# A change to a kernel

A Trainium2 kernel in raw Bass. Each change is traced through the code before it is run; then its result is given, and at the end why.

## The inputs

From the reference program:

~~~python
kernel_name = 'mk_adj_resnorm_d1_adj_r2_04b736'
_drawn_inputs = setup_inputs
def setup_inputs(seed: int=0):
    np.random.seed(seed)
    _w = jnp.asarray
    def _rec_inputs():
        import jax
        import jax.numpy as jnp
        _gk = jax.random.key(seed)
        x = 7.22e-05 + 1 * jax.random.normal(jax.random.fold_in(_gk, 1), (16, 512, 256), jnp.float32)
        _w = (1.0 + jnp.arange(512, dtype=jnp.float32)) ** (-0.5)
        _w = _w / _w.mean()
        _pij = jnp.clip(0.00390625 * _w[:, None] * _w[None, :], 0.0, 1.0)
        _a = jax.random.uniform(jax.random.fold_in(_gk, 2), (512, 512)) < _pij
        _a = jnp.logical_or(_a, jnp.swapaxes(_a, -1, -2))
        _a = jnp.logical_or(_a, jnp.eye(512, dtype=bool))
        _af = _a.astype(jnp.float32)
        _af = _af * jax.random.uniform(jax.random.fold_in(_gk, 3), (512, 512), jnp.float32, 0.05, 0.00390622)
        adj = _af
        return (x, adj)
    x, adj = _rec_inputs()
    def _L0_gnn_setup():
        import jax, jax.numpy as jnp
        import numpy as np
        B, N, D, T = (64, 128, 256, 3)
        def _lin(v, W, b):
            return jnp.einsum('...i,oi->...o', v, W) + b
        key = jax.random.key(seed)
        ks = jax.random.split(key, 12)
        s2 = 1.0 / np.sqrt(2 * D)
        s1 = 1.0 / np.sqrt(D)
        return {'x': jax.random.normal(ks[0], (B, N, D), jnp.float32), 'in_mat': jax.random.uniform(ks[1], (N, N), jnp.float32) / N, 'out_mat': jax.random.uniform(ks[2], (N, N), jnp.float32) / N, 'w3_w': jax.random.normal(ks[3], (D, 2 * D), jnp.float32) * s2, 'w3_b': jnp.zeros((D,), jnp.float32), 'u3_w': jax.random.normal(ks[4], (D, D), jnp.float32) * s1, 'u3_b': jnp.zeros((D,), jnp.float32), 'w4_w': jax.random.normal(ks[5], (D, 2 * D), jnp.float32) * s2, 'w4_b': jnp.zeros((D,), jnp.float32), 'w5_w': jax.random.normal(ks[6], (D, 2 * D), jnp.float32) * s2, 'w5_b': jnp.zeros((D,), jnp.float32), 'u5_w': jax.random.normal(ks[7], (D, D), jnp.float32) * s1, 'u5_b': jnp.zeros((D,), jnp.float32)}
    _L0_gnn_all = _L0_gnn_setup()
    _L0_gnn_in = {k: v for k, v in _L0_gnn_all.items() if k in ('w3_w', 'w3_b', 'u3_w', 'u3_b', 'w4_w', 'w4_b', 'w5_w', 'w5_b', 'u5_w', 'u5_b')}
    del _L0_gnn_all
    return {'x': x, 'adj': adj, 'L0_gnn_w3_w': _L0_gnn_in['w3_w'], 'L0_gnn_w3_b': _L0_gnn_in['w3_b'], 'L0_gnn_u3_w': _L0_gnn_in['u3_w'], 'L0_gnn_u3_b': _L0_gnn_in['u3_b'], 'L0_gnn_w4_w': _L0_gnn_in['w4_w'], 'L0_gnn_w4_b': _L0_gnn_in['w4_b'], 'L0_gnn_w5_w': _L0_gnn_in['w5_w'], 'L0_gnn_w5_b': _L0_gnn_in['w5_b'], 'L0_gnn_u5_w': _L0_gnn_in['u5_w'], 'L0_gnn_u5_b': _L0_gnn_in['u5_b']}
def setup_inputs(seed=0):
    import zlib
    import numpy as np
    out = dict(_drawn_inputs(seed))
    spreads = {'L0_gnn_w3_b': (0.0, 0.462),
     'L0_gnn_u3_b': (0.0, 0.409),
     'L0_gnn_w4_b': (0.0, 0.8),
     'L0_gnn_w5_b': (0.0, 0.1),
     'L0_gnn_u5_b': (0.0, 0.1)}
    factors = {'L0_gnn_w3_w': 3.969, 'L0_gnn_w4_w': 8.0}
    for name, (base, spread) in spreads.items():
        noise = np.random.default_rng([zlib.crc32(name.encode()), seed]).standard_normal(out[name].shape)
        drawn = base * np.exp(spread * noise) if base else spread * noise
        out[name] = jnp.asarray(drawn.astype(out[name].dtype))
    for name, factor in factors.items():
        out[name] = (out[name] * factor).astype(out[name].dtype)
    return out
~~~

## The kernel

This version passes the check below.

~~~python
from contextlib import ExitStack
import concourse.bass as bass
from concourse import mybir
def gated_graph_steps_kernel(nc: bass.Bass, x, adj, w3_w, w3_b, u3_w, u3_b, w4_w, w4_b,
                             w5_w, w5_b, u5_w, u5_b, out):
    F32 = mybir.dt.float32
    F32R = mybir.dt.float32r
    ALU = mybir.AluOpType
    ACT = mybir.ActivationFunctionType
    P = 128
    B, N, D = x.shape
    STEPS = 3
    SLOTS = 2
    PAIRS = B // SLOTS
    UNITS = STEPS * SLOTS
    NT = N // P
    DT = D // P
    HALVES = 2
    EPS = 1e-5
    WARM_UPS = 14
    LAST_STEP = UNITS - SLOTS
    NORMALISED_IN = (1, 2)
    QUAD = 32
    QUADS = P // QUAD
    MOVES = QUADS
    assert NT == QUADS and DT == HALVES and N == 512 and PAIRS >= 3
    def half(p, k, j):
        return 2 * UNITS * p + (2 * k + j + 1)
    def part(p, s, j):
        return 2 * SLOTS * p + (2 * s + j + 1)
    def once(p, s):
        return SLOTS * p + (s + 1)
    def summed(p, s, t):
        return SLOTS * NT * p + (NT * s + t + 1)
    def stored(p):
        return 16 * (p + 1)
    def moved(p, k):
        return 16 * MOVES * STEPS * p + 16 * MOVES * (k // SLOTS + 1)
    def x_moved(p):
        return 16 * MOVES * (p + 1)
    ctx = ExitStack()
    with ctx:
        def sb(name, shape, dt=F32):
            return ctx.enter_context(nc.sbuf_tensor(name, shape, dt))
        def sem(name):
            return ctx.enter_context(nc.semaphore(name))
        adjT_hi = sb("adjT_hi", [P, NT, N], F32R)
        adjT_lo = sb("adjT_lo", [P, NT, N], F32R)
        WEIGHTS = ("u3", "w4", "w3", "w5", "u5")
        wT_hi = {w: sb(f"{w}T_hi", [P, DT, D], F32R) for w in WEIGHTS}
        wT_lo = {w: sb(f"{w}T_lo", [P, DT, D], F32R) for w in WEIGHTS}
        BIASES = ("w3", "w4", "w5", "u3", "u5")
        bias_in = sb("bias_in", [P, len(BIASES), DT])
        bias = sb("bias", [P, 3, DT])
        ident = sb("ident", [P, P])
        minus_half = sb("minus_half", [P, NT])
        table_scratch = sb("table_scratch", [P, 1])
        x_in = [sb(f"x_in{s}", [P, NT, D]) for s in range(SLOTS)]
        x_mixed = [sb(f"x_mixed{s}", [P, NT, D]) for s in range(SLOTS)]
        x_res = [sb(f"x_res{s}", [P, NT, D]) for s in range(SLOTS)]
        x_blocks = [sb(f"x_blocks{s}", [P, NT * D]) for s in range(SLOTS)]
        h_blocks = [sb(f"h_blocks{s}", [P, NT * D]) for s in range(SLOTS)]
        nat = [sb(f"nat{s}", [P, NT * D]) for s in range(SLOTS)]
        nat_hi = [sb(f"nat_hi{s}", [P, NT * D], F32R) for s in range(SLOTS)]
        nat_lo = [sb(f"nat_lo{s}", [P, NT * D], F32R) for s in range(SLOTS)]
        hT = [sb(f"hT{s}", [P, DT, N]) for s in range(SLOTS)]
        hT_hi = [sb(f"hT_hi{s}", [P, DT, N], F32R) for s in range(SLOTS)]
        hT_lo = [sb(f"hT_lo{s}", [P, DT, N], F32R) for s in range(SLOTS)]
        y = [sb(f"y{s}", [P, NT, D]) for s in range(SLOTS)]
        stats = [sb(f"stats{s}", [P, NT, 6]) for s in range(SLOTS)]
        moments = [sb(f"moments{s}", [P, NT, 2]) for s in range(SLOTS)]
        var_eps = [sb(f"var_eps{s}", [P, NT]) for s in range(SLOTS)]
        rstd = [sb(f"rstd{s}", [P, NT]) for s in range(SLOTS)]
        last_stats = sb("last_stats", [P, NT, HALVES, 6])
        aT_hi = sb("aT_hi", [P, DT, N], F32R)
        aT_lo = sb("aT_lo", [P, DT, N], F32R)
        u_sb = sb("u_sb", [P, DT, N])
        r_sb = sb("r_sb", [P, DT, N])
        z_sb = sb("z_sb", [P, DT, N])
        v_sb = sb("v_sb", [P, DT, N])
        rh = sb("rh", [P, DT, N])
        rh_hi = sb("rh_hi", [P, DT, N], F32R)
        rh_lo = sb("rh_lo", [P, DT, N], F32R)
        change = sb("change", [P, DT, N])
        old_product = x_mixed[1][:, :, :].rearrange("p (d t) i -> p d (t i)", d=DT)
        adj_in = sb("adj_in", [P, NT, N])
        w_in = {"w3": v_sb, "w4": r_sb, "w5": z_sb,
                "u3": change[:, 0, :].rearrange("p (t d) -> p t d", t=DT),
                "u5": change[:, 1, :].rearrange("p (t d) -> p t d", t=DT)}
        w_sum = {"w4": rh[:, 0, :].rearrange("p (t d) -> p t d", t=DT),
                 "w3": rh[:, 1, :].rearrange("p (t d) -> p t d", t=DT),
                 "w5": u_sb[:, 0, :].rearrange("p (t d) -> p t d", t=DT)}
        w_nat = {**w_sum, "u3": w_in["u3"], "u5": w_in["u5"]}
        banks = [ctx.enter_context(nc.psum_tensor(f"bank{i}", [P, N], F32)) for i in range(8)]
        u_bank, ra_bank, z_bank, v_bank = banks[0:2], banks[2:4], banks[4:6], banks[6:8]
        PREP = [("adj", 0, 4), ("adj", 1, 5), ("adj", 2, 6), ("adj", 3, 7),
                ("u3", 0, 4), ("w4", 0, 5), ("w3", 0, 6), ("w5", 0, 7), ("u5", 0, 4)]
        SPLIT = {what: q + 1 for q, (what, i, bank) in enumerate(PREP)}
        x_loaded = [sem(f"x_loaded{s}") for s in range(SLOTS)]
        x_mixed_loaded = [sem(f"x_mixed_loaded{s}") for s in range(SLOTS)]
        x_kept = [sem(f"x_kept{s}") for s in range(SLOTS)]
        hT_moved = [sem(f"hT_moved{s}") for s in range(SLOTS)]
        nat_moved = [sem(f"nat_moved{s}") for s in range(SLOTS)]
        y_stored = [sem(f"y_stored{s}") for s in range(SLOTS)]
        adj_loaded = [sem(f"adj_loaded{j}") for j in range(HALVES)]
        w_loaded = {w: sem(f"{w}_loaded") for w in WEIGHTS}
        bias_loaded = sem("bias_loaded")
        prep_done = sem("prep_done")
        u_done = sem("u_done")
        r_done = sem("r_done")
        z_done = sem("z_done")
        v_done = sem("v_done")
        a_done = sem("a_done")
        last_transposed = sem("last_transposed")
        prep_hi = sem("prep_hi")
        u_copied = sem("u_copied")
        r_ready = sem("r_ready")
        z_ready = sem("z_ready")
        v_ready = sem("v_ready")
        rh_hi_ready = sem("rh_hi_ready")
        h_hi_ready = sem("h_hi_ready")
        nat_hi_ready = sem("nat_hi_ready")
        a_hi_ready = sem("a_hi_ready")
        w_added = sem("w_added")
        prep_lo = sem("prep_lo")
        bias_ready = sem("bias_ready")
        r_summed = sem("r_summed")
        z_summed = sem("z_summed")
        rh_ready = sem("rh_ready")
        rh_lo_ready = sem("rh_lo_ready")
        diff_ready = sem("diff_ready")
        change_ready = sem("change_ready")
        h_ready = sem("h_ready")
        h_blocks_ready = sem("h_blocks_ready")
        x_blocks_ready = sem("x_blocks_ready")
        h_lo_ready = sem("h_lo_ready")
        nat_lo_ready = sem("nat_lo_ready")
        a_lo_ready = sem("a_lo_ready")
        moments_ready = sem("moments_ready")
        var_ready = sem("var_ready")
        y_ready = sem("y_ready")
        new_part_ready = sem("new_part_ready")
        last_y_summed = sem("last_y_summed")
        last_y_ready = sem("last_y_ready")
        scratch_ready = sem("scratch_ready")
        ident_zero = sem("ident_zero")
        ident_ready = sem("ident_ready")
        exponent_ready = sem("exponent_ready")
        y_summed = sem("y_summed")
        old_product_ready = sem("old_product_ready")
        old_part_ready = sem("old_part_ready")
        rstd_ready = sem("rstd_ready")
        x_rows = x.rearrange("b (t p) d -> b p t d", p=P)
        x_mixed_rows = x.rearrange("b (p t) d -> b p t d", p=P)
        out_rows = out.rearrange("b (t p) d -> b p t d", p=P)
        HALF = NT * D // HALVES
        def flat_half(t, j):
            return t[:, j * HALF:(j + 1) * HALF]
        def by_quads(t, j):
            return t[:, :].rearrange("p (c a i) -> p a c i", a=QUADS, i=QUAD)[:, 2 * j:2 * j + 2]
        def nat_half(t, j):
            return t[:, :].rearrange("p (a c i) -> p a c i", a=QUADS, i=QUAD)[:, 2 * j:2 * j + 2]
        def residual_rows(s, t):
            h_rows = nat[s][:, :].rearrange("p (a t d i) -> p t d a i", a=QUADS, t=NT, d=DT)
            x_row, y_row = (n[s][:, t, :].rearrange("p (d a i) -> p d a i", d=DT, a=QUADS)
                            for n in (x_res, y))
            return y_row, h_rows[:, t], x_row
        def flat(t):
            return t[:, :, :].rearrange("p t d -> p (t d)")
        block = ctx.enter_context(nc.Block())
        @block.sync
        def _(sp):
            def move_h(p, k):
                s = k % SLOTS
                sp.wait_ge(h_blocks_ready, half(p, k, 1))
                for a in range(QUADS):
                    sp.dma_start(nat[s][:, a * D:(a + 1) * D],
                                 h_blocks[s][a * QUAD:(a + 1) * QUAD, :].rearrange("j (b x) -> j b x", b=QUADS)
                                 ).then_inc(nat_moved[s], 16)
            def move_x(p, s):
                sp.wait_ge(x_blocks_ready, part(p, s, 1))
                for q in range(QUADS):
                    sp.dma_start(hT[s][:, :, q * P:(q + 1) * P],
                                 x_blocks[s][q * QUAD:(q + 1) * QUAD, :].rearrange("i (a d n) -> i a d n",
                                                                                  a=QUADS, d=DT)
                                 ).then_inc(hT_moved[s], 16)
            adj_rows = adj.rearrange("(t p) m -> p t m", p=P)
            columns = N // HALVES
            sp.dma_start(adj_in[:, :, 0:columns], adj_rows[:, :, 0:columns]).then_inc(adj_loaded[0], 16)
            sp.dma_start(x_in[0][:, :, :], x_rows[0]).then_inc(x_loaded[0], 16)
            sp.dma_start(adj_in[:, :, columns:N], adj_rows[:, :, columns:N]).then_inc(adj_loaded[1], 16)
            sp.dma_start(x_mixed[0][:, :, :], x_mixed_rows[0]).then_inc(x_mixed_loaded[0], 16)
            for w, src in (("u3", u3_w), ("w4", w4_w)):
                sp.dma_start(w_in[w][:, :, :], src.rearrange("(t p) i -> p t i", p=P)).then_inc(w_loaded[w], 16)
            move_x(0, 0)
            sp.dma_start(x_in[1][:, :, :], x_rows[1]).then_inc(x_loaded[1], 16)
            sp.dma_start(x_mixed[1][:, :, :], x_mixed_rows[1]).then_inc(x_mixed_loaded[1], 16)
            move_x(0, 1)
            def store(p, s):
                sp.wait_ge(y_ready, once(p, s))
                sp.dma_start(out_rows[SLOTS * p + s], y[s][:, :, :]).then_inc(y_stored[s], 16)
            def pair(p, first, last):
                for k in range(UNITS - 1 if last else UNITS):
                    move_h(p, k)
                    if k == 0:
                        if not first:
                            sp.wait_ge(y_summed, summed(p - 1, 1, NT - 1))
                        for s in range(SLOTS):
                            sp.wait_ge(x_loaded[s], 16 * p + 16)
                            sp.dma_start(x_res[s][:, :, :], x_in[s][:, :, :]).then_inc(x_kept[s], 16)
                    if k >= LAST_STEP and not last:
                        move_x(p + 1, k % SLOTS)
                    if k < LAST_STEP and not last:
                        if k == 0:
                            sp.wait_ge(nat_lo_ready, half(p, 1, 1))
                            sp.wait_ge(x_blocks_ready, part(p, 1, 1))
                            for s in range(SLOTS):
                                sp.wait_ge(x_kept[s], 16 * p + 16)
                        s = k % SLOTS
                        row = SLOTS * p + (SLOTS + s)
                        if k < SLOTS:
                            sp.dma_start(x_mixed[s][:, :, :], x_mixed_rows[row]).then_inc(x_mixed_loaded[s], 16)
                        else:
                            sp.dma_start(x_in[s][:, :, :], x_rows[row]).then_inc(x_loaded[s], 16)
                    if k in NORMALISED_IN and not first:
                        store(p - 1, NORMALISED_IN.index(k))
            pair(0, True, False)
            with sp.Fori(1, PAIRS - 1) as p:
                pair(p, False, False)
            pair(PAIRS - 1, False, True)
            store(PAIRS - 1, 0)
            for i in range(HALVES):
                tiles = slice(i * NT // HALVES, (i + 1) * NT // HALVES)
                sp.wait_ge(last_y_ready, i + 1)
                sp.dma_start(out_rows[B - 1][:, tiles, :], y[1][:, tiles, :]).then_inc(y_stored[1], 16)
            sp.wait_ge(y_stored[0], stored(PAIRS))
            sp.wait_ge(y_stored[1], stored(PAIRS) + 16)
        @block.gpsimd
        def _(pool):
            nc.gpsimd.memset(table_scratch[:, :], 0.0).then_inc(scratch_ready, 1)
            for s in range(SLOTS):
                pool.sem_inc(y_stored[s], 16)
            nc.gpsimd.memset(ident[:, :], 0.0).then_inc(ident_zero, 1)
            pool.wait_ge(ident_zero, 1)
            nc.gpsimd.affine_select(out=ident[:, :], in_=ident[:, :], compare_op=ALU.not_equal, fill=1.0, base=0,
                                    pattern=[[-1, P]], channel_multiplier=1).then_inc(ident_ready, 1)
            pool.wait_ge(adj_loaded[1], 16)
            for w, src in (("w3", w3_w), ("w5", w5_w), ("u5", u5_w)):
                pool.dma_start(w_in[w][:, :, :], src.rearrange("(t p) i -> p t i", p=P)).then_inc(w_loaded[w], 16)
            for i, src in enumerate((w3_b, w4_b, w5_b, u3_b, u5_b)):
                pool.dma_start(bias_in[:, i, :], src.rearrange("(t p) -> p t", p=P),
                               allow_slow_non_contiguous=True).then_inc(bias_loaded, 16)
            nc.gpsimd.memset(minus_half[:, :], -0.5).then_inc(exponent_ready, 1)
            pool.wait_ge(exponent_ready, 1)
            def residual(p, s):
                pool.wait_ge(y_stored[s], stored(p))
                pool.wait_ge(x_kept[s], 16 * p + 16)
                pool.wait_ge(nat_moved[s], moved(p, LAST_STEP + s))
                for t in range(NT):
                    nc.gpsimd.tensor_tensor(*residual_rows(s, t), ALU.add).then_inc(y_summed, 1)
            def inverse_deviation(p, s):
                pool.wait_ge(var_ready, once(p, s))
                nc.gpsimd.tensor_tensor(rstd[s][:, :], var_eps[s][:, :], minus_half[:, :],
                                        ALU.pow).then_inc(rstd_ready, 1)
            with pool.Fori(0, PAIRS - 1) as p:
                for s in range(SLOTS):
                    inverse_deviation(p, s)
            p = PAIRS - 1
            residual(p, 0)
            for j in range(HALVES):
                pool.wait_ge(z_ready, half(p, UNITS - 1, j))
                nc.gpsimd.tensor_tensor(old_product[:, j, :], z_sb[:, j, :], hT[1][:, j, :],
                                        ALU.mult).then_inc(old_product_ready, 1)
                pool.wait_ge(old_product_ready, j + 1)
                nc.gpsimd.tensor_tensor(hT[1][:, j, :], hT[1][:, j, :], old_product[:, j, :],
                                        ALU.subtract).then_inc(old_part_ready, 1)
            for s in range(SLOTS):
                inverse_deviation(p, s)
        @block.tensor
        def _(pe):
            def product(bank, w_hi, w_lo, m_hi, m_lo, first, last):
                nc.tensor.matmul(bank[:, :], w_hi, m_hi, start=first, stop=False)
                nc.tensor.matmul(bank[:, :], w_hi, m_lo, start=False, stop=False)
                return nc.tensor.matmul(bank[:, :], w_lo, m_hi, start=False, stop=last)
            def weigh(bank, w, j, m_hi, m_lo, first=True, last=True):
                for d in range(DT):
                    cols = slice(j * P, (j + 1) * P)
                    done = product(bank, wT_hi[w][:, d, cols], wT_lo[w][:, d, cols], m_hi[:, d, :], m_lo[:, d, :],
                                   first and d == 0, last and d == DT - 1)
                return done
            def adjacency(p, k, j, first=False):
                s = k % SLOTS
                if not first:
                    pe.wait_ge(r_ready, half(p, k - 1, j))
                for t in range(NT):
                    if j == 0 and first and t % (NT // HALVES) == 0:
                        pe.wait_ge(nat_lo_ready, half(p, k, t // (NT // HALVES)))
                    elif j == 0 and t == 0:
                        pe.wait_ge(nat_lo_ready, half(p, k, 1))
                    if j == 0 and first:
                        pe.wait_ge(prep_lo, t + 1)
                    hi, lo = (n[s][:, t * D + j * P:t * D + (j + 1) * P] for n in (nat_hi, nat_lo))
                    done = product(ra_bank[j], hi, lo, adjT_hi[:, t, :], adjT_lo[:, t, :], t == 0, t == NT - 1)
                done.then_inc(a_done, 1)
            def prepare(q):
                what, i, bank = PREP[q]
                if what == "adj":
                    tiles = [adj_in[:, t, i * P:(i + 1) * P] for t in range(NT)]
                else:
                    tiles = [w_nat[what][:, t, d * P:(d + 1) * P] for d in range(DT) for t in range(DT)]
                for n, tile in enumerate(tiles):
                    done = nc.tensor.transpose(banks[bank][:, n * P:(n + 1) * P], tile, ident[:, :])
                done.then_inc(prep_done, 1)
            pe.wait_ge(ident_ready, 1)
            for _ in range(WARM_UPS):
                nc.tensor.transpose(v_bank[0][:, 0:P], ident[:, :], ident[:, :])
            for q in range(NT):
                pe.wait_ge(adj_loaded[q // (NT // HALVES)], 16)
                prepare(q)
            for j in range(HALVES):
                adjacency(0, 0, j, first=True)
            for q in range(NT, len(PREP)):
                w = PREP[q][0]
                if w in w_sum:
                    pe.wait_ge(w_added, 1 + list(w_sum).index(w))
                else:
                    pe.wait_ge(w_loaded[w], 16)
                if w == "u5":
                    pe.wait_ge(prep_lo, SPLIT["u3"])
                prepare(q)
            def pair(p, last):
                for k in range(UNITS):
                    s = k % SLOTS
                    pe.wait_ge(h_lo_ready, half(p, k, 1))
                    for j in range(HALVES):
                        weigh(u_bank[j], "u3", j, hT_hi[s], hT_lo[s]).then_inc(u_done, 1)
                    pe.wait_ge(a_lo_ready, half(p, k, 1))
                    if k == 0:
                        pe.wait_ge(prep_lo, len(PREP))
                    for j in range(HALVES):
                        weigh(ra_bank[j], "w4", j, aT_hi, aT_lo).then_inc(r_done, 1)
                    if k > 0:
                        pe.wait_ge(z_ready, half(p, k - 1, 1))
                    for j in range(HALVES):
                        weigh(z_bank[j], "w3", j, aT_hi, aT_lo).then_inc(z_done, 1)
                    if k > 0:
                        pe.wait_ge(v_ready, half(p, k - 1, 1))
                    for j in range(HALVES):
                        weigh(v_bank[j], "w5", j, aT_hi, aT_lo, last=False)
                    pe.wait_ge(rh_lo_ready, half(p, k, 1))
                    for j in range(HALVES):
                        weigh(v_bank[j], "u5", j, rh_hi, rh_lo, first=False).then_inc(v_done, 1)
                    if k < UNITS - 1 or not last:
                        for j in range(HALVES):
                            adjacency(p, k + 1, j)
                if last:
                    for j in range(HALVES):
                        pe.wait_ge(h_ready, half(p, UNITS - 1, j))
                        for t in range(NT):
                            done = nc.tensor.transpose(u_bank[j][:, t * P:(t + 1) * P],
                                                       hT[1][:, j, t * P:(t + 1) * P], ident[:, :])
                        done.then_inc(last_transposed, 1)
                else:
                    pe.wait_ge(z_ready, half(p, UNITS - 1, 1))
                    pe.wait_ge(v_ready, half(p, UNITS - 1, 1))
            with pe.Fori(0, PAIRS - 1) as p:
                pair(p, False)
            pair(PAIRS - 1, True)
        @block.scalar
        def _(act):
            def state_hi(p, k, s, j):
                nc.scalar.copy(hT_hi[s][:, j, :], hT[s][:, j, :]).then_inc(h_hi_ready, 1)
            def x_state_hi(p, s):
                act.wait_ge(hT_moved[s], x_moved(p))
                for j in range(HALVES):
                    state_hi(p, s, s, j)
            def new_rows(p, s):
                act.wait_ge(x_loaded[s], 16 * p + 16)
                for j in range(HALVES):
                    nc.scalar.copy(flat_half(nat_hi[s], j), flat_half(flat(x_in[s]), j)).then_inc(nat_hi_ready, 1)
            def a_high(p, k, j):
                act.wait_ge(a_done, half(p, k, j))
                nc.scalar.copy(aT_hi[:, j, :], ra_bank[j][:, :]).then_inc(a_hi_ready, 1)
            def load_table():
                nc.scalar.activation(table_scratch[:, :], table_scratch[:, :], ACT.Sigmoid)
            act.wait_ge(scratch_ready, 1)
            load_table()
            for q, (what, i, bank) in enumerate(PREP):
                if q == NT // HALVES:
                    new_rows(0, 0)
                if what == "u3":
                    a_high(0, 0, 0)
                    a_high(0, 0, 1)
                if what == "w4":
                    x_state_hi(0, 0)
                act.wait_ge(prep_done, q + 1)
                dst = adjT_hi[:, i, :] if what == "adj" else flat(wT_hi[what])
                nc.scalar.copy(dst, banks[bank][:, :]).then_inc(prep_hi, 1)
            act.wait_ge(prep_lo, len(PREP))
            def pair(p, last):
                def candidate(k):
                    for j in range(HALVES):
                        act.wait_ge(v_done, half(p, k, j))
                        nc.scalar.activation(v_sb[:, j, :], v_bank[j][:, :], ACT.Tanh,
                                             bias=bias[:, 2, j:j + 1]).then_inc(v_ready, 1)
                for k in range(UNITS):
                    s = k % SLOTS
                    for j in range(HALVES):
                        act.wait_ge(u_done, half(p, k, j))
                        nc.scalar.copy(u_sb[:, j, :], u_bank[j][:, :]).then_inc(u_copied, 1)
                    if 0 < k <= LAST_STEP:
                        for j in range(HALVES):
                            act.wait_ge(h_ready, half(p, k - 1, j))
                            state_hi(p, k + 1, 1 - s, j)
                    elif k == 0:
                        new_rows(p, 1)
                    elif not last:
                        new_rows(p + 1, 0)
                    for j in range(HALVES):
                        act.wait_ge(r_summed, half(p, k, j))
                        if k == 0 and j == 0:
                            act.wait_ge(bias_ready, 3)
                        nc.scalar.activation(r_sb[:, j, :], ra_bank[j][:, :], ACT.Sigmoid,
                                             bias=bias[:, 1, j:j + 1]).then_inc(r_ready, 1)
                    for j in range(HALVES):
                        act.wait_ge(rh_ready, half(p, k, j))
                        nc.scalar.copy(rh_hi[:, j, :], rh[:, j, :]).then_inc(rh_hi_ready, 1)
                    if 0 < k <= LAST_STEP:
                        act.wait_ge(nat_moved[1 - s], moved(p, k - 1))
                        for j in range(HALVES):
                            nc.scalar.copy(by_quads(nat_hi[1 - s], j),
                                           nat_half(nat[1 - s], j)).then_inc(nat_hi_ready, 1)
                    for j in range(HALVES):
                        act.wait_ge(z_summed, half(p, k, j))
                        nc.scalar.activation(z_sb[:, j, :], z_bank[j][:, :], ACT.Sigmoid,
                                             bias=bias[:, 0, j:j + 1]).then_inc(z_ready, 1)
                    if k == 0:
                        x_state_hi(p, 1)
                    if k == UNITS - 1 and not last:
                        x_state_hi(p + 1, 0)
                    candidate(k)
                    if k < UNITS - 1 or not last:
                        for j in range(HALVES):
                            a_high(p, k + 1, j)
            with act.Fori(0, PAIRS - 1) as p:
                load_table()
                pair(p, False)
            pair(PAIRS - 1, True)
        @block.vector
        def _(dve):
            def new_rows_low(p, s):
                for j in range(HALVES):
                    dve.wait_ge(nat_hi_ready, half(p, s, j))
                    nc.vector.tensor_tensor(flat_half(nat_lo[s], j), flat_half(flat(x_in[s]), j),
                                            flat_half(nat_hi[s], j), ALU.subtract).then_inc(nat_lo_ready, 1)
            def transpose_x(p, s):
                dve.wait_ge(x_mixed_loaded[s], 16 * p + 16)
                for d in range(DT):
                    nc.vector.transpose(
                        x_blocks[s][:, :].rearrange("p (a d r t) -> p d a t r", a=QUADS, d=DT, t=NT)[:, d],
                        x_mixed[s][:, :, :].rearrange("p t (d i a) -> p d a t i", d=DT, a=QUADS)[:, d],
                    ).then_inc(x_blocks_ready, 1)
            def state_low(p, k, s):
                for j in range(HALVES):
                    dve.wait_ge(h_hi_ready, half(p, k, j))
                    nc.vector.tensor_tensor(hT_lo[s][:, j, :], hT[s][:, j, :], hT_hi[s][:, j, :],
                                            ALU.subtract).then_inc(h_lo_ready, 1)
            def a_low(p, k, j):
                dve.wait_ge(a_hi_ready, half(p, k, j))
                nc.vector.tensor_tensor(aT_lo[:, j, :], ra_bank[j][:, :], aT_hi[:, j, :],
                                        ALU.subtract).then_inc(a_lo_ready, 1)
            def prepare_low(q):
                what, i, bank = PREP[q]
                hi, lo = (adjT_hi[:, i, :], adjT_lo[:, i, :]) if what == "adj" else \
                    (flat(wT_hi[what]), flat(wT_lo[what]))
                dve.wait_ge(prep_hi, q + 1)
                nc.vector.tensor_tensor(lo, banks[bank][:, :], hi, ALU.subtract).then_inc(prep_lo, 1)
            def add_weight_halves(w):
                dve.wait_ge(w_loaded[w], 16)
                nc.vector.tensor_tensor(w_sum[w], w_in[w][:, :, 0:D], w_in[w][:, :, D:2 * D],
                                        ALU.add).then_inc(w_added, 1)
            for q in range(NT):
                if q == NT // HALVES:
                    new_rows_low(0, 0)
                prepare_low(q)
            transpose_x(0, 0)
            add_weight_halves("w4")
            a_low(0, 0, 0)
            add_weight_halves("w3")
            add_weight_halves("w5")
            a_low(0, 0, 1)
            prepare_low(SPLIT["u3"] - 1)
            state_low(0, 0, 0)
            for q in range(SPLIT["u3"], len(PREP)):
                prepare_low(q)
            dve.wait_ge(bias_loaded, 16 * len(BIASES))
            for i, (a, b) in enumerate((("w3", "u3"), ("w4", "u3"), ("w5", "u5"))):
                nc.vector.tensor_tensor(bias[:, i, :], bias_in[:, BIASES.index(a), :],
                                        bias_in[:, BIASES.index(b), :], ALU.add).then_inc(bias_ready, 1)
            transpose_x(0, 1)
            def pair(p, first, last):
                def update(k, between=None, after=None):
                    s = k % SLOTS
                    def diff(j):
                        dve.wait_ge(v_ready, half(p, k, j))
                        nc.vector.tensor_tensor(change[:, j, :], v_sb[:, j, :], hT[s][:, j, :],
                                                ALU.subtract).then_inc(diff_ready, 1)
                    def gate(j):
                        dve.wait_ge(diff_ready, half(p, k, j))
                        dve.wait_ge(z_ready, half(p, k, j))
                        nc.vector.tensor_tensor(change[:, j, :], z_sb[:, j, :], change[:, j, :],
                                                ALU.mult).then_inc(change_ready, 1)
                    def add(j):
                        dve.wait_ge(change_ready, half(p, k, j))
                        nc.vector.tensor_tensor(hT[s][:, j, :], hT[s][:, j, :], change[:, j, :],
                                                ALU.add).then_inc(h_ready, 1)
                    def blocks(j):
                        dve.wait_ge(h_ready, half(p, k, j))
                        nc.vector.transpose(
                            h_blocks[s][:, :].rearrange("p (b t d i) -> p d b t i", b=QUADS, t=NT, d=DT)[:, j],
                            hT[s][:, j, :].rearrange("p (t j b) -> p b t j", t=NT, b=QUADS),
                        ).then_inc(h_blocks_ready, 1)
                    diff(0)
                    gate(0)
                    diff(1)
                    add(0)
                    gate(1)
                    add(1)
                    a_low(p, k + 1, 0)
                    blocks(0)
                    if between:
                        between[0](*between[1:])
                    a_low(p, k + 1, 1)
                    blocks(1)
                    if after:
                        after[0](*after[1:])
                def residual(p, s):
                    dve.wait_ge(y_stored[s], stored(p))
                    dve.wait_ge(x_kept[s], 16 * p + 16)
                    dve.wait_ge(nat_moved[s], moved(p, LAST_STEP + s))
                    for t in range(NT):
                        nc.vector.tensor_tensor(*residual_rows(s, t), ALU.add).then_inc(y_summed, 1)
                def last_unit():
                    k, s = UNITS - 1, 1
                    def new_part(j):
                        dve.wait_ge(v_ready, half(p, k, j))
                        nc.vector.tensor_tensor(change[:, j, :], z_sb[:, j, :], v_sb[:, j, :],
                                                ALU.mult).then_inc(new_part_ready, 1)
                    def add(j):
                        dve.wait_ge(old_part_ready, j + 1)
                        dve.wait_ge(new_part_ready, j + 1)
                        nc.vector.tensor_tensor(hT[s][:, j, :], hT[s][:, j, :], change[:, j, :],
                                                ALU.add).then_inc(h_ready, 1)
                    def half_residual(j):
                        dve.wait_ge(last_transposed, j + 1)
                        feats = slice(j * P, (j + 1) * P)
                        nc.vector.tensor_tensor(y[s][:, :, feats],
                                                u_bank[j][:, :].rearrange("p (t i) -> p t i", t=NT),
                                                x_res[s][:, :, feats], ALU.add).then_inc(last_y_summed, 1)
                    def half_statistics(j):
                        dve.wait_ge(last_y_summed, j + 1)
                        for t in range(NT):
                            nc.vector.bn_stats(last_stats[:, t, j, :], y[s][:, t, j * P:(j + 1) * P])
                    new_part(0)
                    add(0)
                    new_part(1)
                    dve.wait_ge(y_stored[s], stored(p))
                    dve.wait_ge(x_kept[s], 16 * p + 16)
                    half_residual(0)
                    add(1)
                    half_statistics(0)
                    half_residual(1)
                    half_statistics(1)
                    dve.drain()
                    for t in range(NT):
                        done = nc.vector.bn_aggr(moments[s][:, t, :],
                                                 last_stats[:, t, :, :].rearrange("p j n -> p (j n)"))
                    done.then_inc(moments_ready, 1)
                    variance(p, s)
                    normalise(p, 0)
                    normalise_last(p, s)
                def variance(p, s):
                    dve.wait_ge(moments_ready, once(p, s))
                    nc.vector.tensor_scalar(var_eps[s][:, :], moments[s][:, :, 1], EPS, None,
                                            ALU.add).then_inc(var_ready, 1)
                def statistics(p, s):
                    for t in range(NT):
                        dve.wait_ge(y_summed, summed(p, s, t))
                        nc.vector.bn_stats(stats[s][:, t, :], y[s][:, t, :])
                    dve.drain()
                    for t in range(NT):
                        done = nc.vector.bn_aggr(moments[s][:, t, :], stats[s][:, t, :])
                    done.then_inc(moments_ready, 1)
                    variance(p, s)
                def normalise(p, s):
                    dve.wait_ge(rstd_ready, once(p, s))
                    for t in range(NT):
                        done = nc.vector.tensor_scalar(y[s][:, t, :], y[s][:, t, :], moments[s][:, t, 0:1],
                                                       rstd[s][:, t:t + 1], ALU.subtract, ALU.mult)
                    done.then_inc(y_ready, 1)
                def normalise_last(p, s):
                    dve.wait_ge(rstd_ready, once(p, s))
                    for t in range(NT):
                        done = nc.vector.tensor_scalar(y[s][:, t, :], y[s][:, t, :], moments[s][:, t, 0:1],
                                                       rstd[s][:, t:t + 1], ALU.subtract, ALU.mult)
                        if t % (NT // HALVES) == NT // HALVES - 1:
                            done.then_inc(last_y_ready, 1)
                between, after = {}, {}
                if not last:
                    between[UNITS - 1], after[UNITS - 1] = (residual, p, 0), (statistics, p, 0)
                if not first:
                    between[0], after[0] = (residual, p - 1, 1), (statistics, p - 1, 1)
                    for s in range(SLOTS):
                        between[NORMALISED_IN[s]] = (normalise, p - 1, s)
                for k in range(UNITS):
                    s = k % SLOTS
                    for j in range(HALVES):
                        dve.wait_ge(r_done, half(p, k, j))
                        dve.wait_ge(u_copied, half(p, k, j))
                        nc.vector.tensor_tensor(ra_bank[j][:, :], ra_bank[j][:, :], u_sb[:, j, :],
                                                ALU.add).then_inc(r_summed, 1)
                    for j in range(HALVES):
                        dve.wait_ge(r_ready, half(p, k, j))
                        nc.vector.tensor_tensor(rh[:, j, :], r_sb[:, j, :], hT[s][:, j, :],
                                                ALU.mult).then_inc(rh_ready, 1)
                    for j in range(HALVES):
                        dve.wait_ge(rh_hi_ready, half(p, k, j))
                        nc.vector.tensor_tensor(rh_lo[:, j, :], rh[:, j, :], rh_hi[:, j, :],
                                                ALU.subtract).then_inc(rh_lo_ready, 1)
                    for j in range(HALVES):
                        dve.wait_ge(z_done, half(p, k, j))
                        nc.vector.tensor_tensor(z_bank[j][:, :], z_bank[j][:, :], u_sb[:, j, :],
                                                ALU.add).then_inc(z_summed, 1)
                    if 0 < k <= LAST_STEP:
                        for j in range(HALVES):
                            dve.wait_ge(nat_hi_ready, half(p, k + 1, j))
                            nc.vector.tensor_tensor(by_quads(nat_lo[1 - s], j), nat_half(nat[1 - s], j),
                                                    by_quads(nat_hi[1 - s], j),
                                                    ALU.subtract).then_inc(nat_lo_ready, 1)
                        state_low(p, k + 1, 1 - s)
                    if k == 0:
                        new_rows_low(p, 1)
                        state_low(p, 1, 1)
                    if k in (3, 4) and not last:
                        transpose_x(p + 1, k - 3)
                    if k == UNITS - 1 and not last:
                        new_rows_low(p + 1, 0)
                        state_low(p, UNITS, 0)
                    if last and k == UNITS - 1:
                        statistics(p, 0)
                        last_unit()
                    else:
                        update(k, between.get(k), after.get(k))
            pair(0, True, False)
            with dve.Fori(1, PAIRS - 1) as p:
                pair(p, False, False)
            pair(PAIRS - 1, False, True)
_INS = ['x', 'adj', 'L0_gnn_w3_w', 'L0_gnn_w3_b', 'L0_gnn_u3_w', 'L0_gnn_u3_b', 'L0_gnn_w4_w', 'L0_gnn_w4_b',
        'L0_gnn_w5_w', 'L0_gnn_w5_b', 'L0_gnn_u5_w', 'L0_gnn_u5_b']
_OUTS = [((16, 512, 256), 'float32')]
def kernel(**inputs):
    import numpy as _np
    import concourse.bacc as _bacc
    from concourse import mybir as _mybir
    from concourse.bass_utils import run_bass_kernel_spmd as _run
    nc = _bacc.Bacc("TRN2", target_bir_lowering=False, num_devices=1)
    arrays, args = {}, []
    for name in _INS:
        a = _np.ascontiguousarray(inputs[name])
        arrays[f"in_{name}_dram"] = a
        args.append(nc.dram_tensor(f"in_{name}_dram", a.shape, _mybir.dt.from_np(a.dtype), kind="ExternalInput").ap())
    for i, (shape, dtype) in enumerate(_OUTS):
        dt = _mybir.dt.from_np(_np.dtype(dtype))
        args.append(nc.dram_tensor(f"out_{i}_dram", shape, dt, kind="ExternalOutput").ap())
    gated_graph_steps_kernel(nc, *args)
    r = _run(nc, [arrays], core_ids=[0])
    return r.results[0]["out_0_dram"]
~~~

## The check

Each version is built for the chip and then run in the instruction-level simulator with its race detector on. The run must end, and the outputs must be finite and agree with the reference within bounds. A version can fail by a data race, a semaphore race, a deadlock, NaN or inf, wrong values, a read of memory that it has not written, or a refusal by the build. The simulator fills memory that was never written with NaN and refuses most reads of bytes that still belong to an earlier tile.

## Change 1, to the kernel above

~~~diff
--- before.py
+++ after.py
@@ -106,6 +106,7 @@
         w_loaded = {w: sem(f"{w}_loaded") for w in WEIGHTS}
         bias_loaded = sem("bias_loaded")
         prep_done = sem("prep_done")
+        x_transposed = sem("x_transposed")
         u_done = sem("u_done")
         r_done = sem("r_done")
         z_done = sem("z_done")
@@ -122,6 +123,7 @@
         nat_hi_ready = sem("nat_hi_ready")
         a_hi_ready = sem("a_hi_ready")
         w_added = sem("w_added")
+        first_hT_ready = sem("first_hT_ready")
         prep_lo = sem("prep_lo")
         bias_ready = sem("bias_ready")
         r_summed = sem("r_summed")
@@ -189,10 +191,8 @@
             sp.dma_start(adj_in[:, :, 0:columns], adj_rows[:, :, 0:columns]).then_inc(adj_loaded[0], 16)
             sp.dma_start(x_in[0][:, :, :], x_rows[0]).then_inc(x_loaded[0], 16)
             sp.dma_start(adj_in[:, :, columns:N], adj_rows[:, :, columns:N]).then_inc(adj_loaded[1], 16)
-            sp.dma_start(x_mixed[0][:, :, :], x_mixed_rows[0]).then_inc(x_mixed_loaded[0], 16)
             for w, src in (("u3", u3_w), ("w4", w4_w)):
                 sp.dma_start(w_in[w][:, :, :], src.rearrange("(t p) i -> p t i", p=P)).then_inc(w_loaded[w], 16)
-            move_x(0, 0)
             sp.dma_start(x_in[1][:, :, :], x_rows[1]).then_inc(x_loaded[1], 16)
             sp.dma_start(x_mixed[1][:, :, :], x_mixed_rows[1]).then_inc(x_mixed_loaded[1], 16)
             move_x(0, 1)
@@ -238,6 +238,9 @@
         @block.gpsimd
         def _(pool):
             nc.gpsimd.memset(table_scratch[:, :], 0.0).then_inc(scratch_ready, 1)
+            pool.sem_inc(x_mixed_loaded[0], 16)
+            pool.sem_inc(x_blocks_ready, HALVES)
+            pool.sem_inc(hT_moved[0], 16 * MOVES)
             for s in range(SLOTS):
                 pool.sem_inc(y_stored[s], 16)
             nc.gpsimd.memset(ident[:, :], 0.0).then_inc(ident_zero, 1)
@@ -315,6 +318,13 @@
             for _ in range(WARM_UPS):
                 nc.tensor.transpose(v_bank[0][:, 0:P], ident[:, :], ident[:, :])
             for q in range(NT):
+                if q == NT // HALVES:
+                    pe.wait_ge(x_loaded[0], 16)
+                    for j in range(HALVES):
+                        for t in range(NT):
+                            done = nc.tensor.transpose(u_bank[j][:, t * P:(t + 1) * P],
+                                                       x_in[0][:, t, j * P:(j + 1) * P], ident[:, :])
+                        done.then_inc(x_transposed, 1)
                 pe.wait_ge(adj_loaded[q // (NT // HALVES)], 16)
                 prepare(q)
             for j in range(HALVES):
@@ -325,9 +335,10 @@
                     pe.wait_ge(w_added, 1 + list(w_sum).index(w))
                 else:
                     pe.wait_ge(w_loaded[w], 16)
-                if w == "u5":
+                if w == PREP[-1][0]:
                     pe.wait_ge(prep_lo, SPLIT["u3"])
                 prepare(q)
+            pe.wait_ge(prep_lo, SPLIT["u3"])
             def pair(p, last):
                 for k in range(UNITS):
                     s = k % SLOTS
@@ -389,10 +400,11 @@
                 if q == NT // HALVES:
                     new_rows(0, 0)
                 if what == "u3":
+                    for j in range(HALVES):
+                        act.wait_ge(x_transposed, j + 1)
+                        nc.scalar.copy(hT_hi[0][:, j, :], u_bank[j][:, :]).then_inc(h_hi_ready, 1)
                     a_high(0, 0, 0)
                     a_high(0, 0, 1)
-                if what == "w4":
-                    x_state_hi(0, 0)
                 act.wait_ge(prep_done, q + 1)
                 dst = adjT_hi[:, i, :] if what == "adj" else flat(wT_hi[what])
                 nc.scalar.copy(dst, banks[bank][:, :]).then_inc(prep_hi, 1)
@@ -483,21 +495,24 @@
                 if q == NT // HALVES:
                     new_rows_low(0, 0)
                 prepare_low(q)
-            transpose_x(0, 0)
+            for j in range(HALVES):
+                dve.wait_ge(h_hi_ready, half(0, 0, j))
+                nc.vector.tensor_copy(hT[0][:, j, :], u_bank[j][:, :]).then_inc(first_hT_ready, 1)
+                nc.vector.tensor_tensor(hT_lo[0][:, j, :], u_bank[j][:, :], hT_hi[0][:, j, :],
+                                        ALU.subtract).then_inc(h_lo_ready, 1)
             add_weight_halves("w4")
             a_low(0, 0, 0)
             add_weight_halves("w3")
             add_weight_halves("w5")
             a_low(0, 0, 1)
-            prepare_low(SPLIT["u3"] - 1)
-            state_low(0, 0, 0)
-            for q in range(SPLIT["u3"], len(PREP)):
+            for q in range(NT, len(PREP)):
                 prepare_low(q)
             dve.wait_ge(bias_loaded, 16 * len(BIASES))
             for i, (a, b) in enumerate((("w3", "u3"), ("w4", "u3"), ("w5", "u5"))):
                 nc.vector.tensor_tensor(bias[:, i, :], bias_in[:, BIASES.index(a), :],
                                         bias_in[:, BIASES.index(b), :], ALU.add).then_inc(bias_ready, 1)
             transpose_x(0, 1)
+            dve.wait_ge(first_hT_ready, HALVES)
             def pair(p, first, last):
                 def update(k, between=None, after=None):
                     s = k % SLOTS
~~~

### Trace

1. The hunks, in order.
- New semaphores `x_transposed` and `first_hT_ready`.
- Sync: the load of `x_mixed[0]` and `move_x(0, 0)` go.
- GpSimd: `sem_inc` of `x_mixed_loaded[0]` by 16, `x_blocks_ready` by 2, `hT_moved[0]` by 64.
- TensorE: at q = 2, eight transposes of `x_in[0]` into `u_bank[0..1]` (banks 0, 1), `x_transposed` +1 per bank.
- TensorE: `w == PREP[-1][0]` replaces `"u5"`; one more `prep_lo` wait after the loop.
- ScalarE: at "u3", `hT_hi[0]` copied from `u_bank[j]`; `x_state_hi(0, 0)` goes.
- VectorE: `transpose_x(0, 0)` and `state_low(0, 0, 0)` replaced by a copy to `hT[0]` and a subtract to `hT_lo[0]`; loop from `NT`; wait on `first_hT_ready`.

2. Layout and operands. `x_in[0][p, t, d] = x[0, 128t+p, d]`. The transpose of `x_in[0][:, t, jP:(j+1)P]` lands in columns 128t..128t+127 of bank j, so `u_bank[j][i, n] = x[0, n, 128j+i]`: features on partitions, nodes in natural order, as `adjT_hi[:, i, :]` has them and as the last transposes `hT[1][:, j, t*P:(t+1)*P]` read them. Four fp32 transposes fill 512 columns, one bank; the Trainium skill, "PSUM — Partial Sum Buffer", states four transposes packed in a bank are fine since nothing accumulates. The vector subtract takes one PSUM input only. `x_in[0]` is behind `pe.wait_ge(x_loaded[0], 16)`. Values and legality hold.

3. Counts. `h_hi_ready`: the new copies give 1, 2 = `half(0,0,0)`, `half(0,0,1)`; `x_state_hi(0,1)` gives 3, 4, as before. `h_lo_ready` likewise 1, 2. `PREP[-1][0]` is "u5". `SPLIT["u3"]` = 5; the old sequence ran q = 4, then 5..8; the new runs 4..8. Same nine increments.

4. Does the prologue cycle? TensorE transposes need only the DMA and `ident`. ScalarE at q = 4 waits `x_transposed`, then `a_done` 1, 2, which need `prep_lo` 1..4 and `nat_lo_ready`, all issued on VectorE before its new `h_hi_ready` wait. `w_added` now follows that wait, and `prepare(5)` needs it only after `adjacency`. No cycle forms.

5. Banks 0 and 1. TensorE writes, ScalarE reads behind `x_transposed >= j+1`, VectorE reads behind `h_hi_ready >= j+1`. Bank 1 is read by ScalarE while VectorE reads bank 0: different banks. The next write is `weigh(u_bank[j], "u3", ...)` behind `pe.wait_ge(h_lo_ready, half(0, 0, 1))` = 2. The two `tensor_copy` reads increment `first_hT_ready`, which TensorE never waits on. They precede the subtracts on the same queue; the same skill page calls the VectorE queue strict FIFO, and the subtract of j = 1 is the last of the four. The copy's read counts as finished only by that queue order; this is the weakest new data access, not a shown fault. `wT_hi["u3"]`, `wT_lo["u3"]` are covered by the new `prep_lo >= 5` wait. `hT[0]` is first read by the `rh` product after `dve.wait_ge(first_hT_ready, HALVES)`.

6. Waits that went with the removed blocks: sync `x_blocks_ready >= 2`, VectorE `x_mixed_loaded[0] >= 16`, ScalarE `hT_moved[0] >= 64`. Each value is now supplied by a bare `pool.sem_inc`. These are taken one at a time.

7. `x_blocks_ready`. Incrementers: GpSimd +2 as one update, then `transpose_x(0, 1)` +1, +1 on VectorE. First waiter: `move_x(0, 1)` with `part(0,1,1)` = 0 + (2+1+1) = 4. The total of all three is 4, so the data in `x_blocks[1]` is complete at 4 in any order. Are the two engines' increments ordered? VectorE reaches `transpose_x(0, 1)` after `prep_hi` → `prep_done` → `ident_ready`, and after `bias_loaded`, both produced by GpSimd instructions issued after the `sem_inc`. In time the seed comes first. But no engine waits on `x_blocks_ready` at 2 any more, so no waiter observes the seed before VectorE adds to it; the chain passes through other semaphores whose increments hang on an `affine_select` and on DMAs, not on the `sem_inc`. The Trainium skill, "PSUM — Partial Sum Buffer", treats semaphore operations as a sequencer class separate from engine instructions; it does not say that an engine-attached increment certifies an earlier sequencer update to another engine. Compare `y_stored[s]`: its seed of 16 is met by a direct wait, `dve.wait_ge(y_stored[s], stored(0))` = 16, before `y_ready` lets any store add to it. The new seed has no such wait. The question stays open for the next steps.

8. `x_mixed_loaded[0]`. Seed 16; next increment is sync's load at p = 0, k = 0 (row 2) to 32; waiter `transpose_x(1, 0)` at k = 3 wants 16·1+16 = 32. Sync issues that load after `sp.wait_ge(x_blocks_ready, part(0,1,1))` = 4, a value that includes the GpSimd +2, which was issued after the `x_mixed_loaded[0]` seed on the same sequencer. Middle trip p = 3: wait 80 = seed + 4 loads; last, p+1 = 7: 128 = 16 + 7·16. Counts agree.

9. `hT_moved[0]`. Seed 64; `move_x(1, 0)` at p = 0, k = 4 waits `part(1,0,1)` = 6, then four DMAs add 64; `x_state_hi(1, 0)` waits `x_moved(1)` = 128. At the last use, `x_moved(7)` = 512 = 64 + 7·64. Is this seed ordered with the DMA increments? It is issued after the `x_blocks_ready` seed, so that seed's own +2 does not cover it. No engine waits on `hT_moved[0]` at 64. `y_stored[0] >= 16` (a later `sem_inc`) would cover it, but VectorE first waits on that at k = 5, after `move_x(1, 0)` can be issued. So the seed and the DMA increments have no direct ordering wait; the wait for 128 still needs all five updates.

10. Later overwrites. `x_in[0]` is reloaded at k = 2, after `h_blocks_ready`, far behind `x_transposed`. `x_blocks[0]` and `x_mixed[0]` are first written at p = 0 (k = 3, k = 0) before any read. `move_x(1, 0)` writes `hT[0]` after `move_h(0, 4)`'s wait, unchanged. No unwritten bytes are read.

11. Weighing. Values, counts, shapes and liveness all check out. Every wait on the three seeded semaphores asks for the full sum of all updates that can exist at that time, so no wait can be met by a different set of increments: `x_blocks_ready` 5, 6 come at k = 3, behind `h_lo_ready` for `hT[1]`, which is behind the wait for 4; the next `hT_moved[0]` DMAs come a pair later, behind `h_blocks_ready`. The seeds also precede all other increments through `ident_ready` in GpSimd's program order, so the open question of step 7 leads to no shown failure. The remaining risks are a semaphore race on the unobserved seeds, then the `tensor_copy` read of `u_bank[j]` against the first "u3" matmul, closed by `pe.wait_ge(h_lo_ready, half(p, k, 1))` with the copies ahead on the same FIFO queue. The forecast is a pass.

Verdict before the run: it passes the check (chance of passing: 66 in 100).

### Result

The version passed the check.

## Why change 1 passed

A near version failed with a data race:

~~~text
PsumBankConflict: PSUM bank conflict (core 0): DVE READ(bank0) and the earlier Activation READ(bank0) both use PSUM bank 0, partitions 0-31, and nothing orders them: the earlier instruction is Activation instruction #8 and engine DVE is only synchronized with Activation instructions through #7.
Prior Instruction I-1587 : ACT TensorCopy wait:S[x_transposed]>=1 out=[dt.float32r@hT_hi0_set:[[1024, 128], [1, 512]]] in=[dt.float32@bank0_set:[[512, 128], [1, 512]]]  update:S[h_hi_ready]++1
Current Instruction I-2040 : DVE TensorCopy wait:S[x_transposed]>=1 out=[dt.float32@hT0_set:[[1024, 128], [1, 512]]] in=[dt.float32@bank0_set:[[512, 128], [1, 512]]]  update:S[first_hT_ready]++1
~~~

From that version to this one:

~~~diff
--- before.py
+++ after.py
@@ -497,8 +497,6 @@
                 prepare_low(q)
             for j in range(HALVES):
-                dve.wait_ge(x_transposed, j + 1)
+                dve.wait_ge(h_hi_ready, half(0, 0, j))
                 nc.vector.tensor_copy(hT[0][:, j, :], u_bank[j][:, :]).then_inc(first_hT_ready, 1)
-            for j in range(HALVES):
-                dve.wait_ge(h_hi_ready, half(0, 0, j))
                 nc.vector.tensor_tensor(hT_lo[0][:, j, :], u_bank[j][:, :], hT_hi[0][:, j, :],
                                         ALU.subtract).then_inc(h_lo_ready, 1)
~~~

The change gives `u_bank[j]` two readers on different engines. ScalarE copies it into `hT_hi[0]`, and VectorE copies it into `hT[0]` and subtracts into `hT_lo[0]`. The deciding rule comes from the Trainium skill, "PSUM — Partial Sum Buffer": two engines on one bank × quadrant at once collide, read against read included, and colliding reads can return wrong data. The message applies the same rule.

The line that keeps it right is `dve.wait_ge(h_hi_ready, half(0, 0, j))`, placed before the `tensor_copy`. It asks for 1 at j = 0 and 2 at j = 1, the values raised by ScalarE's own copies of bank 0 and bank 1. Both vector reads of a bank therefore follow ScalarE's read of it.

The near version had `dve.wait_ge(x_transposed, j + 1)` there. That orders the copy after TensorE's write but not after ScalarE's read. The message names the pair: I-1587 on ACT and I-2040 on DVE, both waiting only on `x_transposed>=1` and both reading bank0. Its `h_hi_ready` wait came in a later loop and covered only the subtract.

The next "u3" matmul into these banks waits on `h_lo_ready >= 2`. The simulator accepted that order; a chip run is not run.

The trace in hindsight. The forecast was right. Step 5 decided it: "ScalarE reads behind `x_transposed >= j+1`, VectorE reads behind `h_hi_ready >= j+1`", though it did not state the read-against-read rule and ranked other risks higher. Step 8 holds on recount: `transpose_x(4, 0)` waits 16·4+16 = 80, the seed plus four loads. Step 11 is false at "asks for the full sum of all updates that can exist at that time": `move_x(1, 0)` waits for 6 on `x_blocks_ready` behind `move_h(0, 4)`, whose `h_blocks_ready` comes after `transpose_x(1, 1)` on VectorE, so the updates to 7 and 8 are already issued. That does no harm, because the seed was already counted in the earlier wait for 4 and VectorE issues its later updates in order. The pass settles, for the simulator only, the doubts of steps 7 and 9 about the unobserved seeds on `x_blocks_ready` and `hT_moved[0]`, and the doubt of step 5 about the `tensor_copy` read against the first "u3" matmul. That last closure rested on VectorE queue order.

To carry over. When a change gives one PSUM bank readers on both ScalarE and VectorE, check that the second reader is ordered after the first, as here by a wait on a semaphore raised by the first reader's instruction. A shared wait on the TensorE producer orders neither read against the other.
